# A change to a kernel

A Trainium2 kernel in raw Bass for eight cores. Each change is traced through the code before it is run; then its result is given, and at the end why.

## The inputs

From the reference program:

~~~python
kernel_name = 'mk_macaron_d2_jaxref_r8_9ea596'
~~~

The reference program's inputs, by name, type and shape, before any split over the cores:

~~~text
L0_attn_x: float32 [32, 256, 128]
L0_attn_w_qkv: float32 [384, 128]
L0_attn_w_proj: float32 [128, 128]
L0_attn_b_proj: float32 [128]
L0_ffn_W_r: float32 [128, 128]
L0_ffn_W_k: float32 [128, 128]
L0_ffn_W_v: float32 [128, 128]
L0_ffn_mu_r: float32 [128]
L0_ffn_mu_k: float32 [128]
L1_attn_W_qkv: float32 [128, 3072]
L1_attn_b_qkv: float32 [3072]
L1_attn_W_out: float32 [1024, 128]
L1_attn_b_out: float32 [128]
L1_ffn_weight: float32 [128, 128]
L1_ffn_alpha: float32 [1]
L1_ffn_bias: float32 [128]
~~~

## The kernel

This version passes the check below. Parts that the changes do not touch are left out, as marked.

~~~python
from contextlib import ExitStack
import numpy as np
import concourse.bass as bass
import concourse.mybir as mybir
from concourse.bass_utils import run_bass_kernel_spmd
F32 = mybir.dt.float32
F32R = mybir.dt.float32r
ALU = mybir.AluOpType
ACT = mybir.ActivationFunctionType
AX_X = mybir.AxisListType.X
CORES = 8
BATCH, S, C = 32, 256, 128
NB = BATCH // CORES
P = 128
J = S // P
H, D = 16, 64
HD = H * D
PAIRS = H // 2
# ... lines 19 to 28 left out
HOPS_IN = (0.29, 0.13, 0.13, 0.13, 2.0)
LEAD, SLACK = (0.5, 0.25) + (0.0,) * 8, 0.4
RANK = (-1, -1, -1, -1) + (-1,) * 6
NEVER = 1e6
DVE_PIECES = (0, 1, 4, 5)
NORM, UPDATE = "dve", "dve"
# ... lines 35 to 40 stand in the diff
        eng.wait_ge(sem, value)
class Pair:
    def __init__(self, n):
# ... lines 44 to 49 stand in the diff
    def exists(self):
        return 0 <= self.n < NB * PAIRS
def macaron_kernel(nc, x_in, w_qkv0, w_proj0, b_proj0, W_r, W_k, W_v, mu_r, mu_k,
                   W_qkv1, b_qkv1, W_out1, b_out1, w_tern, alpha, bias_tern, pos_t, x_out):
    ctx = ExitStack()
    with ctx:
        def sb(name, shape, dt=F32):
            return ctx.enter_context(nc.sbuf_tensor(name, shape, dt))
        def sem(name):
            return ctx.enter_context(nc.semaphore(name))
        def sems(prefix, names):
            return {n: sem(f"{prefix}_{n}") for n in names.split()}
        x = sb("x", [P, NB, J, C])
        ident, ones = sb("ident", [P, P]), sb("ones", [P, P])
# ... lines 64 to 68 left out
        FR, FK, FV, WQ, WK, WV, WP, TW = range(8)
# ... lines 70 to 89 left out
        wqk_hi, wqk_lo = sb("wqk_hi", [P, 2, HD], F32R), sb("wqk_lo", [P, 2, HD], F32R)
        wvo_hi, wvo_lo = sb("wvo_hi", [P, H, C], F32R), sb("wvo_lo", [P, H, C], F32R)
        wout = sb("wout", [P, PAIRS, C])
        bqkv = sb("bqkv", [P, 3, PAIRS])
# ... lines 94 to 102 stand in the diff
        m_rows = sb("m_rows", [2 * J, 2, P], F32R)
        wvT = v1[:, 0, 0:PAIRS, 0:C]
        rden1 = sb("rden1", [P, 2, 2, J])
# ... lines 106 to 112 stand in the diff
            return ap.rearrange("p (j c) -> p j c", j=J)
        def in_order(ap):
            return ap.rearrange("c (p j) -> c j p", j=J)
        u = sems("setup", "consts_ready ident_zeroed x_loaded0 x_loaded ffn_w_loaded attn0_w_loaded tern_w_loaded "
# ... lines 117 to 123 stand in the diff
        N_CONSTS = 4
        MU_BANK, FR_BANK, FKV_BANK, ATTN0_BANK, TERN_BANK, BQKV_BANK = 2, 6, 3, 3, 3, 3
        def setup_sync(sp):
            sp.dma_start(x_flat[:, 0, :], xin_v[:, 0, :]).then_inc(u["x_loaded0"], 16)
# ... lines 128 to 139 left out
            sp.dma_start(bqkv_rows[:, :], b_qkv1.rearrange("(r c) -> r c", c=P)).then_inc(u["attn1_b_loaded"], 16)
            for half in range(2):
# ... lines 142 to 152 stand in the diff
            act.dma_start(w_raw[:, FK, :], W_k).then_inc(u["ffn_w_loaded"], 16)
        def setup_pool(pool):
            pool.memset(ident[:, :], 0.0).then_inc(u["ident_zeroed"], 1)
            pool.wait_ge(u["ident_zeroed"], 1)
            pool.affine_select(out=ident[:, :], in_=ident[:, :], compare_op=ALU.not_equal, fill=1.0, base=0,
                               pattern=[[-1, P]], channel_multiplier=1).then_inc(u["consts_ready"], 1)
# ... lines 159 to 168 stand in the diff
            pe.wait_ge(u["ffn_w_loaded"], 16 * 5)
            pe.transpose(banks[MU_BANK][:, 0:2], mu_rows[:, :], ident[0:2, 0:2]).then_inc(u["mu_ready"], 1)
            pe.transpose(banks[FR_BANK][:, 0:P], w_raw[:, FR, :], ident[:, :]).then_inc(u["ffn_wT_ready"], 1)
# ... lines 172 to 184 stand in the diff
            dve.tensor_scalar(mu[:, 2:4], banks[MU_BANK][:, 0:2], -1.0, 1.0, ALU.mult, ALU.add).then_inc(u["mu_ready"], 1)
# ... lines 186 to 196 left out
        def attn0_w_pe(pe):
# ... lines 198 to 200 left out
            for i, k in enumerate((WV, WP)):
                mm = pe.transpose(banks[ATTN0_BANK][:, (i + 1) * P:(i + 2) * P], w_raw[:, k, :], ident[:, :])
# ... lines 203 to 237 left out
            pool.tensor_scalar(btern_b[:, :], btern_b[:, :], 0.5, None, ALU.mult).then_inc(u["btern_ready"], 1)
        PIECE = 512
        PIECES = 2 * HD // PIECE
# ... lines 241 to 244 left out
            def run(act):
                cols, (hi, _) = w1_piece(i)
                act.wait_ge(u["attn1_w_loaded"], 16)
                act.copy(hi, w1_raw[:, cols]).then_inc(u["w1_hi"], 1)
            return run
        def w1_lo(i):
            def run(eng):
                cols, (hi, lo) = w1_piece(i)
                eng.wait_ge(u["w1_hi"], i + 1)
                eng.tensor_tensor(lo, w1_raw[:, cols], hi.bitcast(F32), ALU.subtract).then_inc(u["w1_lo"], 1)
            return run
        VO_BANK, HALF_PAIRS = 3, PAIRS // 2
# ... lines 257 to 260 left out
            def run(pe):
                pe.wait_ge(u["attn1_w_loaded"], 16)
                if half:
                    pe.wait_ge(u["vo_T"], half)
                else:
                    pe.wait_ge(u["bout_ready"], 1)
                for i in range(HALF_PAIRS):
                    at = 2 * HD + (half * HALF_PAIRS + i) * P
                    mm = pe.transpose(banks[VO_BANK][:, i * P:(i + 1) * P], w1_raw[:, at:at + P], ident[:, :])
                mm.then_inc(u["vo_turned"], 1)
            return run
        def vo_turned_act(half):
            def run(act):
                act.wait_ge(u["vo_turned"], half + 1)
                act.copy(wvT[:, half * HALF_PAIRS:(half + 1) * HALF_PAIRS, :],
                         banks[VO_BANK][:, :].rearrange("p (i c) -> p i c", c=P)).then_inc(u["vo_T"], 1)
            return run
        def vo_pe(i):
            def run(pe):
                half, par = divmod(i, 2)
                r = slice(par * D, (par + 1) * D)
                pe.wait_ge(u["attn1_b_loaded"], 16 * 4)
                pe.wait_ge(u["vo_T"], 2)
                if i:
                    pe.wait_ge(u["vo_lo"], i)
                for k in range(HALF_PAIRS):
                    mm = pe.matmul(banks[VO_BANK][:, k * P:(k + 1) * P], wvT[r, half * HALF_PAIRS + k, :],
                                   wout[r, half * HALF_PAIRS + k, :], start=True, stop=True)
                mm.then_inc(u["vo_ready"], 1)
            return run
        def vo_hi_act(i):
            def run(act):
                act.wait_ge(u["vo_ready"], i + 1)
                act.copy(wvo_hi[:, vo_heads(i), :], banks[VO_BANK][:, :].rearrange("p (h c) -> p h c", c=C)
                         ).then_inc(u["vo_hi"], 1)
            return run
        def vo_lo_dve(i):
            def run(dve):
                dve.wait_ge(u["vo_hi"], i + 1)
                dve.tensor_tensor(wvo_lo[:, vo_heads(i), :], banks[VO_BANK][:, :].rearrange("p (h c) -> p h c", c=C),
                                  wvo_hi[:, vo_heads(i), :].bitcast(F32), ALU.subtract).then_inc(u["vo_lo"], 1)
            return run
        VO_GROUPS = 4
# ... lines 304 to 325 left out
        LN = "stats moments var_ready rstd xn_ready t_ready"
# ... lines 327 to 444 left out
        def attn0_layer(at, q, before):
# ... lines 446 to 450 left out
            def pe(eng, step, s):
                A, B = CHAIN_BANKS[s][at]
# ... lines 453 to 494 left out
            def act(eng, step, s):
                A, B = CHAIN_BANKS[s][at]
# ... lines 497 to 620 left out
        t_d = sems("td", LN + " bias_added xT_ready y_ready updated")
        s_e = sems("se", LN + " x_hi_ready x_lo_ready")
        t_f = sems("tf", LN + " bias_added xT_ready y_ready updated")
# ... lines 624 to 636 stand in the diff
            return 7 if par and apart(t) else 6
        def on_dve(t, par):
            return par == 0 or t.pr == PAIRS - 1
        def added(n):
            return J * (n + 1 + (n + 1) // PAIRS)
        HALF = (slice(0, D), slice(D, P))
# ... lines 643 to 654 left out
        def misc_before(t, place):
            at = [use[:2] for use in MISC_USES].index((t.pr, place)) + len(MISC_USES) * t.b
            for before in range(at - 1, -1, -1):
                b, k = divmod(before, len(MISC_USES))
                _, _, what, part, back = MISC_USES[k]
# ... lines 660 to 676 stand in the diff
            if name in ("misc 0", "misc 1"):
# ... lines 678 to 692 left out
        HOPS = dict(zip(("pe", "act", "dve", "pool", "sp"), HOPS_IN))
# ... lines 694 to 701 left out
        def done(engine, name, n):
            return part_end.get((engine, name, n), NEVER) + HOPS[engine] if n >= 0 else 0.0
# ... lines 704 to 726 left out
        def part_ready(engine, name, t):
# ... lines 728 to 736 left out
            if name == "bias":
                return done("dve", "normalise", (b - 1) * PAIRS + NORMALISE_AT)
# ... lines 739 to 790 stand in the diff
                return done("pe", "weigh odd", n)
            if name == "divide odd":
                b_2, pr_2 = divmod(n - b - 2, PAIRS - 1)
# ... lines 794 to 807 stand in the diff
        chain_plan.append([(0, *planned) for planned in (
# ... lines 809 to 812 left out
        chain_plan.append([(i, *planned) for i in range(PIECES) for planned in (
            ("act", w1_hi_act(i), 0.59),
# ... lines 815 to 821 stand in the diff
                ("pe", vo_pe(i), 1.2), ("act", vo_hi_act(i), 0.59), ("dve", vo_lo_dve(i), 0.72))])
        for engine, *names in PARTS:
# ... lines 824 to 826 left out
        after = {(0, 1, "queries"): [(ATTN0_W, 0)], (0, 3, "project"): [(TERN_W, 0)],
                 (0, 3, "bias"): [(TERN_W, 0)], (TERN_W, 0, tern_w_pe): [(ATTN0_W, 0)],
                 (BIASES, 0, bqkv_pe): [(TERN_W, 0)], (VO, 0, chain_plan[VO][0][2]): [(BIASES, 0)], (3, AWAY, "turn"): [(2, END)]}
        chain_steps = {name: [] for name in ("pe", "act", "dve", "pool", "sp")}
        free = dict.fromkeys(chain_steps, 0.0)
        place, last = [0] * CHAINS, [None] * CHAINS
        ready = [*STARTS, *LOADED] + [0.0] * len(PARTS)
        ended, part_end, misc_end, pe_us = {}, {}, {}, []
        def passed(s, layer, step):
            return (layer, step) not in {planned[::2][:2] for planned in chain_plan[s][place[s]:]}
# ... lines 837 to 843 stand in the diff
            begin = max(free[engine], ready[s] + hop)
            if (s, layer, step) == (0, 0, "keys"):
                begin = max(begin, FIRST_WEIGHTS)
# ... lines 847 to 857 stand in the diff
                return RANK[s], s - LOOP
            return layer + STAGE.get(step, 0), IN_STEP[engine].index(step)
        while any(place[s] < len(chain_plan[s]) for s in range(CHAINS)):
            begins = {s: could_begin(s) for s in range(CHAINS) if place[s] < len(chain_plan[s])}
            soonest = min(begins, key=begins.get)
# ... lines 863 to 868 stand in the diff
            free[engine] = begin + us
            if engine == "pe":
# ... lines 871 to 878 left out
            if place[s] == len(chain_plan[s]) or chain_plan[s][place[s]][0] != layer:
                ended[s, layer] = begin + us
# ... lines 881 to 887 stand in the diff
        def keep_warm(pe, count):
# ... lines 889 to 904 left out
        def wait_o_read(eng, t, par):
            if par == 0 or t.pr == PAIRS - 1:
                wait(eng, q["x_added"], added(t.n - 1) + J * (par + 1) if t.n >= 0 else 0)
# ... lines 908 to 963 stand in the diff
                    if t.n == APART_FROM and par == 1:
                        eng.wait_ge(s_e["x_lo_ready"], NB)
# ... lines 966 to 970 left out
                for j in range(J):
                    for c in range(J):
                        mm = eng.matmul(o_head(t, par)[:, j, :], p1[:, t.slot, par, c, j * P:(j + 1) * P],
                                        v1[:, c, 2 * t.pr + par, :], start=(c == 0), stop=(c == J - 1))
                mm.then_inc(q["pv_ready"], 1)
            def misc(t, place):
# ... lines 977 to 1005 left out
                else:
                    eng.wait_ge(t_f["xT_ready"], b + 1)
                    for j in range(J):
                        mm = eng.matmul(halves(MISC)[:, j, :], xT[:, b, 1 + j * P:1 + (j + 1) * P], wT[:, TW, :],
# ... lines 1010 to 1037 stand in the diff
                if what == "values":
                    g, j = divmod(part, J)
                    eng.wait_ge(q["v_ready"], b * VG + part + 1)
                    wait(eng, q["pv_ready"], (b - 1) * H + (g + 1) * HG)
# ... lines 1042 to 1046 left out
            def divide_odd(t):
# ... lines 1048 to 1050 left out
                for j in range(J):
                    eng.activation(o_odd[:, k % 2, j, :], o_head(t, 1)[:, j, 0:C], ACT.Copy,
                                   scale=rden1[:, t.slot, 1, j:j + 1]).then_inc(q["odd_divided"], 1)
            def part(name, t):
# ... lines 1055 to 1084 stand in the diff
                eng.wait_ge(q["pv_ready"], 2 * t.n + par + 1)
                if par:
                    wait(eng, q["odd_divided"], J * (t.n - t.b - 1))
                eng.reciprocal(rden1[:, t.slot, par, :], o_head(t, par)[:, :, C]).then_inc(q["rden_ready"], 1)
# ... lines 1089 to 1096 left out
            def finish(b):
                eng.wait_ge(q["odd_added"], (PAIRS - 1) * (b + 1))
                eng.wait_ge(q["x_added"], added((b + 1) * PAIRS - 1))
                eng.tensor_tensor(x[:, b], x[:, b], odd_sum[:, b % 2], ALU.add).then_inc(q["updated"], 1)
# ... lines 1101 to 1138 stand in the diff
                    divide(t, int(name == "odd"))
                elif name == "finish":
                    finish(t.b - 1)
                elif name == "normalise":
# ... lines 1143 to 1163 stand in the diff
                    if t.pr == 0:
                        eng.wait_ge(u["bout_ready"], 1)
                        wait(eng, q["updated"], t.b - 1)
# ... lines 1167 to 1176 left out
                    eng.wait_ge(t_f["bias_added"], t.b - 1)
# ... lines 1178 to 1196 stand in the diff
                    b = t.b - 2
# ... lines 1198 to 1211 left out
        def _(pe):
            pe.wait_ge(u["consts_ready"], N_CONSTS)
            setup_pe(pe)
            run_chains(pe, "pe", attn1_pe(pe))
# ... lines 1216 to 1227 stand in the diff
          'L1_ffn_weight', 'L1_ffn_alpha', 'L1_ffn_bias']
# ... lines 1229 to 1235 left out
def build_program(arrays):
    nc = bass.Bass("TRN2", target_bir_lowering=False)
    args = [nc.dram_tensor(name, shape, dt, kind="ExternalInput").ap() for name, shape, dt in arrays]
    args.append(nc.dram_tensor("out", (NB, S, C), F32, kind="ExternalOutput").ap())
# ... lines 1240 to 1249 left out
~~~

## The check

Each version is built for the chip and then run in the instruction-level simulator with its race detector on. The run must end, and the outputs must be finite and agree with the reference within bounds. A version can fail by a data race, a semaphore race, a deadlock, NaN or inf, wrong values, a read of memory that it has not written, or a refusal by the build. The simulator fills memory that was never written with NaN and refuses most reads of bytes that still belong to an earlier tile.

## Change 1, to the kernel above

~~~diff
--- before.py
+++ after.py
@@ -35,6 +35,8 @@
 WARM_GAP, WARM_SHARE = 0.3, 0.6
 AWAY = 2
 SIDE = True
+SLOTS = 4
+SWITCH, STICK = 0.14, 0.5
 APART_FROM = 14
 def wait(eng, sem, value):
     if value > 0:
@@ -44,6 +46,7 @@
         self.n = n
         self.b, self.pr = divmod(n, PAIRS)
         self.slot = n % 2
+        self.at = n % SLOTS
     def back(self, lag):
         return Pair(self.n - lag)
     @property
@@ -94,9 +97,8 @@
         bqk = bqkv[:, 0:2]
         pos = sb("pos", [P, S])
         x_hi, x_lo = sb("x_hi", [P, NB, S], F32R), sb("x_lo", [P, NB, S], F32R)
-        qk_parts = sb("qk_parts", [P, 2, 4, PAIRS, S], F32R)
-        q_twice, k_ones = qk_parts[:, :, 0], qk_parts[:, :, 1]
-        k_parts, q_rest = qk_parts[:, :, 2], qk_parts[:, :, 3]
+        q_hi, q_lo, k_hi, k_lo = (sb(n, [P, SLOTS, S], F32R) for n in ("q_hi", "q_lo", "k_hi", "k_lo"))
+        max_at, max_row = sb("max_at", [P, P], F32R), sb("max_row", [P, 2, S], F32R)
         k_sum = sb("k_sum", [P, 2, S])
         v1 = sb("v1", [P, J, H, VW])
         nm1 = sb("nm1", [P, 2, 2 * J])
@@ -106,7 +108,13 @@
         o_odd, odd_sum = sb("o_odd", [P, 2, J, C]), sb("odd_sum", [P, 2, J, C])
         w1_raw = sb("w1_raw", [P, 3 * HD])
         p1 = w1_raw[:, 0:4 * J * S].rearrange("p (s h c q) -> p s h c q", s=2, h=2, c=J)
-        banks = [ctx.enter_context(nc.psum_tensor(f"bank{i}", [P, 512], F32)) for i in range(8)]
+        def bank(name, width=1):
+            return ctx.enter_context(nc.psum_tensor(name, [P, 512 * width], F32))
+        bank0, bank12, bank3, bank45, bank6, bank7 = (
+            bank(name, width) for name, width in (("bank0", 1), ("bank12", 2), ("bank3", 1), ("bank45", 2),
+                                                  ("bank6", 1), ("bank7", 1)))
+        banks = [bank0, bank12[:, 0:512], bank12[:, 512:1024], bank3, bank45[:, 0:512], bank45[:, 512:1024],
+                 bank6, bank7]
         def halves(b, w=C):
             return banks[b][:, 0:J * w].rearrange("p (j c) -> p j c", j=J)
         def two(ap):
@@ -117,7 +125,7 @@
                           "bias_loaded attn1_w_loaded attn1_b_loaded mu_ready ffn_wT_ready ffn_w_ready "
                           "attn0_wT_ready attn0_w_ready tern_abs tern_sum tern_chain tern_wT_ready tern_w_ready "
                           "vo_turned vo_T vo_ready vo_hi vo_lo btern_ready bqkv_T_ready bqk_ready bv_rows_ready bout_ready "
-                          "w1_hi w1_lo attn1_zeroed ones_rows v_ones")
+                          "w1_hi w1_lo max_at_zeroed max_at_ready v_ones")
         xin_v = x_in.rearrange("b (p j) c -> p b (j c)", j=J)
         xout_v = x_out.rearrange("b (p j) c -> p b (j c)", j=J)
         x_flat = x[:, :, :, :].rearrange("p b j c -> p b (j c)")
@@ -142,11 +150,6 @@
                 sp.dma_start(pos[half * D:(half + 1) * D, :], pos_t).then_inc(u["attn1_b_loaded"], 16)
             sp.dma_start(wout[:, :, :], W_out1.rearrange("(i p) e -> p i e", p=P)).then_inc(u["attn1_b_loaded"], 16)
             sp.dma_start(w1_raw[:, :], W_qkv1[:, :]).then_inc(u["attn1_w_loaded"], 16)
-            sp.wait_ge(u["attn1_zeroed"], 4)
-            sp.wait_ge(u["consts_ready"], N_CONSTS)
-            for par, row in ((0, D), (1, 0)):
-                sp.dma_start(k_ones[row:row + 1, par].bitcast(F32).rearrange("o i (h c) -> o (i h) c", c=P),
-                             ones[0:PAIRS * J, :]).then_inc(u["ones_rows"], 16)
         def setup_act_loads(act):
             for row, m in ((0, mu_r), (1, mu_k)):
                 act.dma_start(mu_rows[row:row + 1, :], m.rearrange("(o c) -> o c", o=1)).then_inc(u["ffn_w_loaded"], 16)
@@ -159,10 +162,14 @@
             pool.memset(ones[:, :], 1.0).then_inc(u["consts_ready"], 1)
             pool.memset(minus_half[:, :], -0.5).then_inc(u["consts_ready"], 1)
             pool.memset(xT[:, :, 0:1], 0.0).then_inc(u["consts_ready"], 1)
-        def zeros_pool(par):
-            def run(pool):
-                pool.memset(k_ones[:, par].bitcast(F32), 0.0).then_inc(u["attn1_zeroed"], 1)
-            return run
+        def max_rows_pool(pool):
+            pool.memset(max_at[:, :].bitcast(F32), 0.0).then_inc(u["max_at_zeroed"], 1)
+            pool.memset(max_row[:, :, :].bitcast(F32), 0.0).then_inc(u["max_at_ready"], 1)
+            pool.wait_ge(u["max_at_zeroed"], 1)
+            pool.wait_ge(u["max_at_ready"], 1)
+            for row in (0, D):
+                pool.memset(max_at[row:row + 1, :].bitcast(F32), 1.0).then_inc(u["max_at_ready"], 1)
+            pool.wait_ge(u["max_at_ready"], 3)
         def setup_pe(pe):
             for _ in range(WARM_UP):
                 pe.transpose(banks[MU_BANK][:, 0:P], ident[:, :], ident[:, :])
@@ -172,13 +179,6 @@
             for i, k in enumerate((FK, FV)):
                 mm = pe.transpose(banks[FKV_BANK][:, i * P:(i + 1) * P], w_raw[:, k, :], ident[:, :])
             mm.then_inc(u["ffn_wT_ready"], 1)
-        def zeros_dve(dve):
-            dve.memset(q_rest[:, 0].bitcast(F32), 0.0).then_inc(u["attn1_zeroed"], 1)
-        def zeros_act(act):
-            act.wait_ge(u["consts_ready"], N_CONSTS)
-            act.activation(q_rest[:, 1].rearrange("p i (h c) -> p (i h) c", c=P),
-                           ones[:, :].unsqueeze(1).to_broadcast([P, PAIRS * J, P]), ACT.Copy,
-                           scale=0.0).then_inc(u["attn1_zeroed"], 1)
         def setup_dve(dve):
             dve.wait_ge(u["mu_ready"], 1)
             dve.tensor_copy(mu[:, 0:2], banks[MU_BANK][:, 0:2]).then_inc(u["mu_ready"], 1)
@@ -624,13 +624,12 @@
         layer_sems = (f_a, a_b, f_c, t_d, s_e)
         layers = (ffn_layer(0, f_a, None), attn0_layer(1, a_b, f_a), ffn_layer(2, f_c, a_b), tern_layer(3, t_d, f_c),
                   split_layer(4, s_e, t_d))
-        q = sems("b", "k_ready q_ready q_hi_ready q_lo_ready k_sum_ready k_hi_ready k_lo_ready v_ready v_copied "
+        q = sems("b", "qk_ready q_hi_ready q_lo_ready k_sum_ready k_hi_ready k_lo_ready v_ready v_copied "
                       "max_scored max_ready mT_ready mT_copied scores_ready exp_ready pv_ready rden_ready x_added "
                       "odd_divided odd_added updated")
         m_placed = [sem(f"b_m_placed{i}") for i in range(2)]
-        again_placed = [sem(f"b_again_placed{i}") for i in range(PAIRS)]
         stored = sem("x_stored")
-        Q_BANK, K_BANK, MAX_BANK, MISC, S_BANK = 0, 1, 2, 3, (4, 5)
+        QK_BANK, MAX_BANK, MISC, S_BANK = 0, (1, 2), 3, (4, 5)
         def apart(t):
             return t.n >= APART_FROM
         def o_bank(t, par):
@@ -660,17 +659,17 @@
                 if in_misc(what, b - back):
                     return what, part, b - back
             return None
-        STAGE = {"keys": 0, "queries": 0, "sums": 0, "split keys": 0, "split queries": 0, "rest of keys": 0,
-                 "rest of queries": 1, "place again": 1, "maxima 0": 3, "maxima 1": 3, "turn maxima": 3,
-                 "turned maxima": 3, "place maxima": 3, "scores 0": 5, "scores 1": 5, "exp 0": 5, "exp 1": 5,
+        STAGE = {"project": 0, "sums": 0, "split keys": 0, "split queries": 0, "rest of keys": 0,
+                 "rest of queries": 0, "maxima": 3, "turn maxima": 3,
+                 "turned maxima": 3, "place maxima": 3, "scores": 5, "exp": 5,
                  "weigh even": 5, "weigh odd": 6, "even": 6, "odd": 6, "divide odd": 6, "add odd": 6}
-        PART_US = {("pe", "maxima"): 0.236, ("pe", "weigh"): 0.9, ("pe", "scores"): 0.475, ("pe", "keys"): 0.354,
-                   ("pe", "queries"): 0.354, ("pe", "turn"): 0.11,
-                   ("act", "exp"): 0.59, ("act", "turned"): 0.27, ("act", "split"): 0.86, ("act", "misc"): 0.59,
-                   ("dve", "rest"): 0.96, ("dve", "maxima"): 0.69, ("dve", "even"): 0.9, ("dve", "odd"): 0.15, ("act", "divide"): 0.6, ("pool", "add"): 0.75,
-                   ("dve", "finish"): 1.3, ("dve", "sums"): 0.48,
+        PART_US = {("pe", "maxima"): 0.25, ("pe", "weigh"): 0.9, ("pe", "scores"): 0.97, ("pe", "project"): 0.71,
+                   ("pe", "turn"): 0.11,
+                   ("act", "exp"): 1.0, ("act", "turned"): 0.27, ("act", "split"): 0.38, ("act", "misc"): 0.59,
+                   ("dve", "rest"): 0.48, ("dve", "maxima"): 1.22, ("dve", "even"): 0.9, ("dve", "odd"): 0.15,
+                   ("act", "divide"): 0.6, ("pool", "add"): 0.75, ("dve", "finish"): 1.3, ("dve", "sums"): 0.48,
                    ("dve", "normalise"): 0.72, ("dve", "tern"): 0.42,
-                   ("pool", "rest"): 1.6, ("pool", "deviation"): 1.05, ("pool", "bias"): 0.75, ("sp", "place"): 0.9,
+                   ("pool", "rest"): 0.75, ("pool", "deviation"): 1.05, ("pool", "bias"): 0.75, ("sp", "place"): 0.9,
                    ("sp", "store"): 0.5}
         MISC_US = {"values": 0.71, "tern turn": 0.25, "tern project": 0.45}
         def has_part(engine, name, t):
@@ -739,52 +738,45 @@
             if name == "store":
                 return done("dve", "misc 0", n)
             loaded = ended.get((b, END), NEVER) + HOPS["dve"]
-            if name == "keys":
-                return max(loaded, done("dve", "sums", n - 1), ended.get((SPLITS, PIECES - 1), NEVER) + HOPS["dve"])
-            if name == "queries":
-                return max(loaded, done("dve", "rest of queries", n - 1), ended.get((SPLITS, PIECES - 1), NEVER) + HOPS["dve"])
+            if name == "project":
+                return max(loaded, done("dve", "sums", n - 1), done("dve", "rest of queries", n - 1),
+                           ended.get((SPLITS, PIECES - 1), NEVER) + HOPS["dve"])
             if name == "sums":
-                return max(done("pe", "keys", n), done("pool", "rest of keys", n - 2), done("act", "split keys", n - 2),
-                           ended.get((BIASES, 0), NEVER))
+                return max(done("act", "split queries", n), done("pool", "rest of keys", n - 2),
+                           done("act", "split keys", n - 2))
             if name == "split keys":
-                return max(done("dve", "sums", n), done("pe", "scores 1", n - PAIRS))
+                return max(done("dve", "sums", n), done("pe", "scores", n - SLOTS))
             if name == "rest of keys":
                 return done("act", "split keys", n)
             if name == "split queries":
-                return max(done("pe", "queries", n), done("pe", "scores 1", n - PAIRS))
+                return max(done("pe", "project", n), done("pe", "scores", n - SLOTS), ended.get((BIASES, 0), NEVER))
             if name == "rest of queries":
                 return done("act", "split queries", n)
-            if name == "place again":
-                return max(done("act", "split queries", n), done("act", "split keys", n))
-            if name == "maxima 0" and engine == "pe":
-                return max(done("pool", "rest of keys", n), done("sp", "place again", n),
-                           done("act", "turned maxima", n - 1))
-            if name == "maxima 1" and engine == "pe":
-                return done("dve", "maxima 0", n)
-            if engine == "dve" and name[:6] == "maxima":
-                return max(done("pe", name, n), done("pe", "turn maxima", n - 2))
+            if name == "maxima" and engine == "pe":
+                return max(done("act", "split keys", n), done("act", "turned maxima", n - 1))
+            if name == "maxima":
+                return max(done("pe", "maxima", n), done("pe", "turn maxima", n - 2))
             if name == "turn maxima":
-                return done("dve", "maxima 1", n)
+                return done("dve", "maxima", n)
             if name == "turned maxima":
                 return max(done("pe", "turn maxima", n), done("sp", "place maxima", n - 2))
             if name == "place maxima":
-                return done("act", "turned maxima", n)
-            if name[:6] == "scores":
+                return max(done("act", "turned maxima", n), done("pe", "scores", n - 2))
+            if name == "scores":
                 first = [] if n else [ended.get((1, END), NEVER) + HOPS["dve"], ended.get((3, AWAY - 1), NEVER) + HOPS["dve"]]
                 return max([done("sp", "place maxima", n), done("dve", "rest of queries", n),
-                            done("act", "exp" + name[6:], n - 1)] + first)
-            if name[:3] == "exp":
-                return max(done("pe", "scores" + name[3:], n),
-                           done("pe", "weigh odd" if name[-1] == "1" else "weigh even", n - 2))
+                            done("pool", "rest of keys", n), done("act", "exp", n - 1)] + first)
+            if name == "exp":
+                return max(done("pe", "scores", n), done("pe", "weigh odd", n - 2))
             if name == "weigh even":
                 free_at = done("dve", "even", n - 1) if n > APART_FROM else odd_done(n - 1)
-                return max(done("act", "exp 0", n), free_at, ended.get((VO, VO_GROUPS), NEVER),
+                return max(done("act", "exp", n), free_at, ended.get((VO, VO_GROUPS), NEVER),
                            misc_done("act", ("values", J * (t.pr // PG) + J - 1, b)))
             if name == "weigh odd":
                 free_at = odd_done(n - 1) if apart(t) else done("dve", "even", n)
                 if n == APART_FROM:
                     free_at = max(free_at, *(ended.get((s, END), NEVER) + HOPS["dve"] for s in range(NB)))
-                return max(done("act", "exp 1", n), free_at)
+                return max(done("act", "exp", n), free_at)
             if name == "even":
                 return done("pe", "weigh even", n)
             if name == "odd":
@@ -794,14 +786,14 @@
                 return max(done("dve", "odd", n), done("pool", "add odd", b_2 * PAIRS + pr_2))
             return done("act", "divide odd", n)
         ATTN0_W, TERN_W, SPLITS, BIASES, ZEROS, VO = range(NB, NB + 6)
-        PARTS = [("pe", "maxima 0", "maxima 1", "turn maxima"), ("pe", "weigh even", "weigh odd"),
-                 ("pe", "misc 0", "misc 1"), ("pe", "scores 0", "scores 1"), ("pe", "keys"), ("pe", "queries"),
-                 ("act", "misc 0", "misc 1"), ("act", "divide odd"), ("act", "exp 0", "exp 1"), ("act", "turned maxima"),
+        PARTS = [("pe", "maxima", "turn maxima"), ("pe", "weigh even", "weigh odd"),
+                 ("pe", "misc 0", "misc 1"), ("pe", "scores"), ("pe", "project"),
+                 ("act", "misc 0", "misc 1"), ("act", "divide odd"), ("act", "exp"), ("act", "turned maxima"),
                  ("act", "split queries"), ("act", "split keys"),
-                 ("dve", "rest of queries"), ("dve", "maxima 0", "maxima 1"), ("dve", "even", "odd"),
+                 ("dve", "rest of queries"), ("dve", "maxima"), ("dve", "even", "odd"),
                  ("dve", "misc 0", "finish", "normalise"), ("dve", "sums"),
                  ("pool", "rest of keys"), ("pool", "add odd"), ("pool", "bias", "deviation"),
-                 ("sp", "place again"), ("sp", "place maxima"), ("sp", "store")]
+                 ("sp", "place maxima"), ("sp", "store")]
         LOOP = NB + 6
         CHAINS = LOOP + len(PARTS)
         chain_plan = [[(at, *planned) for at, layer in enumerate(layers) for planned in layer["plan"][s]] for s in range(NB)]
@@ -815,7 +807,7 @@
             ("dve", w1_lo(i), 0.75, SIDE) if i in DVE_PIECES else ("pool", w1_lo(i), 1.3, SIDE))])
         chain_plan.append([(0, *planned) for planned in (
             ("pe", bqkv_pe, 0.1), ("act", bqkv_act, 0.2), ("pe", bv_rows_pe, 1.8), ("dve", bout_dve, 0.3))])
-        chain_plan.append([(par, "pool", zeros_pool(par), 1.8) for par in range(2)] + [(2, "pool", v_ones_pool, 0.3)])
+        chain_plan.append([(0, "pool", max_rows_pool, 0.9), (1, "pool", v_ones_pool, 0.3)])
         chain_plan.append([(0, *planned) for half in range(2) for planned in (
             ("pe", vo_turn_pe(half), 0.45), ("act", vo_turned_act(half), 0.59))] + [
             (1 + i, *planned) for i in range(VO_GROUPS) for planned in (
@@ -837,7 +829,7 @@
         def could_begin(s):
             layer, engine, step = chain_plan[s][place[s]][:3]
             if s >= LOOP:
-                return max(free[engine], part_ready(engine, step, Pair(layer)))
+                return max(free[engine], part_ready(engine, step, Pair(layer))) + (SWITCH if rows(s) and not in_rows[0] else 0.0)
             if 0 < s < NB and place[s - 1] < len(chain_plan[s - 1]) and not passed(s - 1, layer, step):
                 return NEVER
             hop = 0.0 if last[s] is None else HOPS[last[s]]
@@ -847,11 +839,13 @@
             for chain, at in after.get((s, layer, step), ()):
                 begin = max(begin, ended.get((chain, at), NEVER) + HOPS["dve"])
             return begin
-        IN_STEP = dict(pe=("maxima 0", "weigh odd", "misc 0", "maxima 1", "scores 0", "scores 1", "keys", "queries",
-                           "turn maxima", "misc 1", "weigh even"),
-                       act=("misc 0", "exp 0", "exp 1", "divide odd", "turned maxima", "split queries", "misc 1", "split keys"),
-                       dve=("rest of queries", "maxima 0", "maxima 1", "even", "odd", "misc 0", "finish", "normalise", "sums"),
-                       pool=("rest of keys", "add odd", "bias", "deviation"), sp=("place again", "place maxima", "store"))
+        IN_STEP = dict(pe=("turn maxima", "maxima", "scores", "weigh odd", "misc 0", "project", "misc 1", "weigh even"),
+                       act=("misc 0", "split queries", "turned maxima", "exp", "divide odd", "split keys", "misc 1"),
+                       dve=("sums", "rest of queries", "maxima", "even", "odd", "misc 0", "finish", "normalise"),
+                       pool=("rest of keys", "add odd", "bias", "deviation"), sp=("place maxima", "store"))
+        in_rows = [False]
+        def rows(s):
+            return s >= LOOP and chain_plan[s][place[s]][1:3] in (("pe", "maxima"), ("pe", "scores"))
         def order(s):
             layer, engine, step = chain_plan[s][place[s]][:3]
             if s < LOOP:
@@ -863,6 +857,11 @@
             engine = chain_plan[soonest][place[soonest]][1]
             s = min((s for s in begins if chain_plan[s][place[s]][1] == engine
                      and begins[s] <= begins[soonest] + (LEAD[s] if s < LOOP else SLACK)), key=order)
+            together = [k for k in begins if in_rows[0] and rows(k) and begins[k] <= begins[soonest] + STICK]
+            if engine == "pe" and together:
+                s = min(together, key=order)
+            if engine == "pe":
+                in_rows[0] = rows(s)
             begin = begins[s]
             layer, engine, step, us, *side = chain_plan[s][place[s]]
             chain_steps[engine].append((begin, s, layer, step))
@@ -881,7 +880,7 @@
         warm = {}
         at, seen = 0.0, False
         for k, (begin, s, layer, step) in enumerate(chain_steps["pe"]):
-            seen = seen or (s >= LOOP and step == "maxima 0")
+            seen = seen or (s >= LOOP and step == "maxima")
             if k and not seen and begin - at > WARM_GAP:
                 warm[k] = int((begin - at - WARM_GAP) * WARM_SHARE / 0.11)
             at = begin + pe_us[k]
@@ -908,56 +907,60 @@
             else:
                 wait(eng, q["odd_divided"], J * (t.n - t.b) + J if t.n >= 0 else 0)
         def attn1_pe(eng):
-            def project(t, z):
+            def project(t):
                 if t.pr == 0:
                     eng.wait_ge(s_e["x_lo_ready"], t.b + 1)
                 if t.n == 0:
                     eng.wait_ge(u["w1_lo"], PIECES)
-                wait(eng, q["k_sum_ready"] if z else q["q_lo_ready"], t.n if z else 2 * t.n)
+                wait(eng, q["k_sum_ready"], t.n)
+                wait(eng, q["q_lo_ready"], t.n)
                 cols = slice(t.pr * P, (t.pr + 1) * P)
-                out = banks[K_BANK if z else Q_BANK][:, 0:S]
-                eng.matmul(out, wqk_hi[:, z, cols], x_hi[:, t.b, :], start=True, stop=False)
-                eng.matmul(out, wqk_hi[:, z, cols], x_lo[:, t.b, :], start=False, stop=False)
-                eng.matmul(out, wqk_lo[:, z, cols], x_hi[:, t.b, :], start=False,
-                           stop=True).then_inc(q["k_ready"] if z else q["q_ready"], 1)
-            def row_max(t, par):
-                if t.n == 0 and par == 0:
+                for z in range(2):
+                    out = halves(QK_BANK, S)[:, z, :]
+                    eng.matmul(out, wqk_hi[:, z, cols], x_hi[:, t.b, :], start=True, stop=False)
+                    eng.matmul(out, wqk_hi[:, z, cols], x_lo[:, t.b, :], start=False, stop=False)
+                    mm = eng.matmul(out, wqk_lo[:, z, cols], x_hi[:, t.b, :], start=False, stop=True)
+                mm.then_inc(q["qk_ready"], 1)
+            def row_max(t):
+                if t.n == 0:
                     eng.wait_ge(u["mu_ready"], 3)
-                    eng.wait_ge(u["attn1_zeroed"], 4)
-                    eng.wait_ge(u["ones_rows"], 16 * 2)
-                if par == 0:
-                    eng.wait_ge(again_placed[t.pr], 32 * (t.b + 1))
-                    eng.wait_ge(q["k_lo_ready"], 2 * (t.n + 1))
-                    wait(eng, q["mT_copied"], t.n)
-                else:
-                    eng.wait_ge(q["max_ready"], 2 * t.n + 1)
+                    eng.wait_ge(s_e["x_lo_ready"], 1)
+                eng.wait_ge(q["q_hi_ready"], t.n + 1)
+                eng.wait_ge(q["k_hi_ready"], t.n + 1)
+                wait(eng, q["mT_copied"], t.n)
                 for j in range(J):
-                    mm = eng.matmul(halves(MAX_BANK, S)[:, j, :], q_twice[:, par, t.pr, j * P:(j + 1) * P],
-                                    k_parts[:, par, t.pr, :], start=True, stop=True)
-                mm.then_inc(q["max_scored"], 1)
+                    for par, r in enumerate(HALF):
+                        mm = eng.matmul(halves(MAX_BANK[par], S)[:, j, :], q_hi[r, t.at, j * P:(j + 1) * P],
+                                        k_hi[r, t.at, :], start=True, stop=True)
+                        if j == J - 1:
+                            mm.then_inc(q["max_scored"], 1)
             def turn_maxima(t):
-                eng.wait_ge(q["max_ready"], 2 * (t.n + 1))
-                eng.transpose(banks[MAX_BANK][0:2 * J, 0:P], nm1[:, t.slot, :], ident[:, :]).then_inc(q["mT_ready"], 1)
-            def scores(t, par):
-                if t.n == 0 and par == 0:
+                eng.wait_ge(q["max_ready"], t.n + 1)
+                eng.transpose(banks[MAX_BANK[0]][0:2 * J, 0:P], nm1[:, t.slot, :], ident[:, :]).then_inc(q["mT_ready"], 1)
+            def scores(t):
+                if t.n == 0:
                     eng.wait_ge(s_e["x_lo_ready"], 2)
-                elif t.n == 0:
                     eng.wait_ge(layer_sems[AWAY - 1]["updated"], NB)
-                if par == 0:
-                    eng.wait_ge(m_placed[t.slot], 32 * (t.n // 2 + 1))
-                    eng.wait_ge(q["q_lo_ready"], 2 * (t.n + 1))
-                wait(eng, q["exp_ready"], 2 * t.n + par - 1)
+                    eng.wait_ge(u["max_at_ready"], 3)
+                eng.wait_ge(m_placed[t.slot], 32 * (t.n // 2 + 1))
+                eng.wait_ge(q["q_lo_ready"], t.n + 1)
+                eng.wait_ge(q["k_lo_ready"], t.n + 1)
+                wait(eng, q["exp_ready"], t.n)
                 for c in range(J):
                     keys = slice(c * P, (c + 1) * P)
-                    out = halves(S_BANK[par], S)[:, c, :]
-                    eng.matmul(out, k_parts[:, par, t.pr, keys], q_twice[:, par, t.pr, :], start=True, stop=False)
-                    mm = eng.matmul(out, k_ones[:, par, t.pr, keys], q_rest[:, par, t.pr, :], start=False, stop=True)
-                mm.then_inc(q["scores_ready"], 1)
+                    terms = ((k_hi[:, t.at, keys], q_hi[:, t.at, :]), (k_lo[:, t.at, keys], q_hi[:, t.at, :]),
+                             (k_hi[:, t.at, keys], q_lo[:, t.at, :]), (max_at[:, :], max_row[:, t.slot, :]))
+                    for i, (k_part, q_part) in enumerate(terms):
+                        for par, r in enumerate(HALF):
+                            mm = eng.matmul(halves(S_BANK[par], S)[:, c, :], k_part[r], q_part[r], start=(i == 0),
+                                            stop=(i == len(terms) - 1))
+                            if c == J - 1 and i == len(terms) - 1:
+                                mm.then_inc(q["scores_ready"], 1)
             def weigh(t, par):
                 if t.n == 0 and par == 0:
                     eng.wait_ge(s_e["x_lo_ready"], 2)
                     eng.wait_ge(u["v_ones"], 1)
-                eng.wait_ge(q["exp_ready"], 2 * t.n + par + 1)
+                eng.wait_ge(q["exp_ready"], t.n + 1)
                 if par == 0 and t.pr % PG == 0:
                     eng.wait_ge(q["v_copied"], t.b * VG + J * (t.pr // PG + 1))
                 if apart(t):
@@ -1010,28 +1013,26 @@
                                         start=True, stop=True)
                     mm.then_inc(t_f["y_ready"], 1)
             def part(name, t):
-                if name in ("maxima 0", "maxima 1"):
-                    row_max(t, int(name[-1]))
+                if name == "maxima":
+                    row_max(t)
                 elif name == "turn maxima":
                     turn_maxima(t)
-                elif name == "keys":
-                    project(t, 1)
-                elif name == "queries":
-                    project(t, 0)
+                elif name == "project":
+                    project(t)
                 elif name in ("misc 0", "misc 1"):
                     misc(t, int(name[-1]))
-                elif name in ("scores 0", "scores 1"):
-                    scores(t, int(name[-1]))
+                elif name == "scores":
+                    scores(t)
                 elif name == "weigh even":
                     weigh(t, 0)
                 elif name == "weigh odd":
                     weigh(t, 1)
             return part
         def attn1_act(eng):
-            def exp(t, par):
-                eng.wait_ge(q["scores_ready"], 2 * t.n + par + 1)
-                wait(eng, q["pv_ready"], 2 * (t.n - 2) + par + 1)
-                eng.activation(p1[:, t.slot, par, :, :], halves(S_BANK[par], S), ACT.Exp,
+            def exp(t):
+                eng.wait_ge(q["scores_ready"], 2 * (t.n + 1))
+                wait(eng, q["pv_ready"], 2 * (t.n - 1))
+                eng.activation(p1[:, t.slot, :, :, :].rearrange("p h c q -> p (h c q)"), bank45[:, :], ACT.Exp,
                                scale=ATTN1_SCALE).then_inc(q["exp_ready"], 1)
             def misc(t, place):
                 what, part, b = misc_use(t, place)
@@ -1055,30 +1056,24 @@
                 if name == "turned maxima":
                     eng.wait_ge(q["mT_ready"], t.n + 1)
                     wait(eng, m_placed[t.slot], 32 * (t.n // 2))
-                    eng.copy(m_rows[:, t.slot, :], banks[MAX_BANK][0:2 * J, 0:P]).then_inc(q["mT_copied"], 1)
+                    eng.copy(m_rows[:, t.slot, :], banks[MAX_BANK[0]][0:2 * J, 0:P]).then_inc(q["mT_copied"], 1)
                 elif name in ("misc 0", "misc 1"):
                     misc(t, int(name[-1]))
-                elif name in ("exp 0", "exp 1"):
-                    exp(t, int(name[-1]))
+                elif name == "exp":
+                    exp(t)
                 elif name == "divide odd":
                     divide_odd(t)
                 elif name == "split keys":
-                    if t.n == 0:
-                        eng.wait_ge(u["attn1_zeroed"], 4)
                     eng.wait_ge(q["k_sum_ready"], t.n + 1)
-                    wait(eng, q["scores_ready"], 2 * (t.n - PAIRS + 1))
-                    for par in range(2):
-                        r = HALF[par]
-                        eng.copy(k_ones[r, par, t.pr, :], k_sum[r, t.slot, :]).then_inc(q["k_hi_ready"], 1)
+                    wait(eng, q["scores_ready"], 2 * (t.n - SLOTS + 1))
+                    eng.copy(k_hi[:, t.at, :], k_sum[:, t.slot, :]).then_inc(q["k_hi_ready"], 1)
                 elif name == "split queries":
                     if t.n == 0:
                         eng.wait_ge(u["bqk_ready"], 1)
-                    eng.wait_ge(q["q_ready"], t.n + 1)
-                    wait(eng, q["scores_ready"], 2 * (t.n - PAIRS + 1))
-                    for par in range(2):
-                        r = HALF[par]
-                        eng.activation(q_twice[r, par, t.pr, :], banks[Q_BANK][r, 0:S], ACT.Identity,
-                                       bias=bqk[r, 0, t.pr:t.pr + 1]).then_inc(q["q_hi_ready"], 1)
+                    eng.wait_ge(q["qk_ready"], t.n + 1)
+                    wait(eng, q["scores_ready"], 2 * (t.n - SLOTS + 1))
+                    eng.activation(q_hi[:, t.at, :], halves(QK_BANK, S)[:, 0, :], ACT.Identity,
+                                   bias=bqk[:, 0, t.pr:t.pr + 1]).then_inc(q["q_hi_ready"], 1)
             return part
         def attn1_dve(eng):
             def divide(t, par):
@@ -1101,38 +1096,32 @@
                 eng.wait_ge(q["updated"], b + 1)
                 ln_stats(eng, t_f, b)
                 ln_moments(eng, t_f, b)
-            def reduce(t, par):
-                eng.wait_ge(q["max_scored"], 2 * t.n + par + 1)
+            def reduce(t):
+                eng.wait_ge(q["max_scored"], 2 * (t.n + 1))
                 wait(eng, q["mT_ready"], t.n - 1)
-                eng.tensor_reduce(nm1[:, t.slot, par * J:(par + 1) * J], halves(MAX_BANK, S), AX_X, ALU.max,
+                eng.tensor_reduce(nm1[:, t.slot, :], bank12[:, :].rearrange("p (i k) -> p i k", k=S), AX_X, ALU.max,
                                   negate=True).then_inc(q["max_ready"], 1)
             def tern_update(b):
                 eng.wait_ge(t_f["y_ready"], b + 1)
                 eng.wait_ge(t_f["bias_added"], b + 1)
                 eng.tensor_tensor(x[:, b], x[:, b], halves(MISC), ALU.add).then_inc(t_f["updated"], 1)
             def part(name, t):
-                if name in ("maxima 0", "maxima 1"):
-                    reduce(t, int(name[-1]))
+                if name == "maxima":
+                    reduce(t)
                 elif name == "rest of queries":
-                    if t.n == 0:
-                        eng.wait_ge(u["attn1_zeroed"], 4)
-                    for par in range(2):
-                        r = HALF[par]
-                        eng.wait_ge(q["q_hi_ready"], 2 * t.n + par + 1)
-                        eng.scalar_tensor_tensor(out=q_rest[r, par, t.pr, :], in0=banks[Q_BANK][r, 0:S],
-                                                 scalar=bqk[r, 0, t.pr:t.pr + 1],
-                                                 in1=q_twice[r, par, t.pr, :].bitcast(F32),
-                                                 op0=ALU.add, op1=ALU.subtract).then_inc(q["q_lo_ready"], 1)
+                    eng.wait_ge(q["q_hi_ready"], t.n + 1)
+                    eng.scalar_tensor_tensor(out=q_lo[:, t.at, :], in0=halves(QK_BANK, S)[:, 0, :],
+                                             scalar=bqk[:, 0, t.pr:t.pr + 1], in1=q_hi[:, t.at, :].bitcast(F32),
+                                             op0=ALU.add, op1=ALU.subtract).then_inc(q["q_lo_ready"], 1)
                 elif name == "misc 0":
                     tern_update(t.b - 2)
                 elif name == "sums":
                     if t.n == 0:
-                        eng.wait_ge(u["bqk_ready"], 1)
                         eng.wait_ge(u["attn1_b_loaded"], 16 * 4)
-                    eng.wait_ge(q["k_ready"], t.n + 1)
-                    wait(eng, q["k_lo_ready"], 2 * (t.n - 1))
-                    wait(eng, q["k_hi_ready"], 2 * (t.n - 1))
-                    eng.scalar_tensor_tensor(out=k_sum[:, t.slot, :], in0=banks[K_BANK][:, 0:S],
+                    eng.wait_ge(q["q_hi_ready"], t.n + 1)
+                    wait(eng, q["k_lo_ready"], t.n - 1)
+                    wait(eng, q["k_hi_ready"], t.n - 1)
+                    eng.scalar_tensor_tensor(out=k_sum[:, t.slot, :], in0=halves(QK_BANK, S)[:, 1, :],
                                              scalar=bqk[:, 1, t.pr:t.pr + 1], in1=pos[:, :], op0=ALU.add,
                                              op1=ALU.add).then_inc(q["k_sum_ready"], 1)
                 elif name in ("even", "odd"):
@@ -1143,21 +1132,17 @@
                     ln_normalise(eng, t_f, t.b - 1)
             return part
         def rest_of_keys(eng, t):
-            for par in range(2):
-                r = HALF[par]
-                eng.wait_ge(q["k_hi_ready"], 2 * t.n + par + 1)
-                wait(eng, q["k_lo_ready"], 2 * t.n + par)
-                eng.tensor_tensor(k_parts[r, par, t.pr, :], k_sum[r, t.slot, :],
-                                  k_ones[r, par, t.pr, :].bitcast(F32), ALU.subtract).then_inc(q["k_lo_ready"], 1)
+            eng.wait_ge(q["k_hi_ready"], t.n + 1)
+            wait(eng, q["scores_ready"], 2 * (t.n - SLOTS + 1))
+            eng.tensor_tensor(k_lo[:, t.at, :], k_sum[:, t.slot, :], k_hi[:, t.at, :].bitcast(F32),
+                              ALU.subtract).then_inc(q["k_lo_ready"], 1)
         def attn1_pool(eng):
             def part(name, t):
-                splits = 2 * min(t.n + 1, NB * PAIRS)
                 if name == "rest of keys":
                     if t.n == 0:
-                        for made, value in (("attn1_zeroed", 4), ("btern_ready", 1), ("w1_lo", PIECES)):
+                        for made, value in (("btern_ready", 1), ("w1_lo", PIECES)):
                             eng.wait_ge(u[made], value)
                     rest_of_keys(eng, t)
-                    eng.wait_ge(q["k_lo_ready"], splits)
                 elif name == "add odd":
                     k = t.n - t.b
                     eng.wait_ge(q["odd_divided"], J * (k + 1))
@@ -1178,19 +1163,13 @@
             return part
         def attn1_sync(eng):
             def part(name, t):
-                if name == "place again":
-                    for par in range(2):
-                        r, o = HALF[par], HALF[1 - par]
-                        eng.wait_ge(q["q_hi_ready"], 2 * t.n + par + 1)
-                        eng.wait_ge(q["k_hi_ready"], 2 * t.n + par + 1)
-                        eng.dma_start(qk_parts[o, par, 0:3:2, t.pr, :].bitcast(F32),
-                                      qk_parts[r, par, 0:2, t.pr, :].bitcast(F32)
-                                      ).then_inc(again_placed[t.pr], 16)
-                elif name == "place maxima":
+                if name == "place maxima":
                     eng.wait_ge(q["mT_copied"], t.n + 1)
-                    for par, row in ((0, D), (1, 0)):
-                        eng.dma_start(q_rest[row:row + 1, par, t.pr, :].bitcast(F32)
-                                      .rearrange("o (j p) -> o j p", j=J),
+                    wait(eng, q["scores_ready"], 2 * (t.n - 1))
+                    if t.n == 0:
+                        eng.wait_ge(u["max_at_ready"], 3)
+                    for par, row in enumerate((0, D)):
+                        eng.dma_start(max_row[row:row + 1, t.slot, :].bitcast(F32).rearrange("o (j p) -> o j p", j=J),
                                       m_rows[par * J:(par + 1) * J, t.slot, :].bitcast(F32)
                                       ).then_inc(m_placed[t.slot], 16)
                 elif name == "store":
@@ -1216,12 +1195,10 @@
         @block.scalar
         def _(act):
             setup_act_loads(act)
-            zeros_act(act)
             setup_act(act)
             run_chains(act, "act", attn1_act(act))
         @block.vector
         def _(dve):
-            zeros_dve(dve)
             run_chains(dve, "dve", attn1_dve(dve))
 INPUTS = ['L0_attn_x', 'L0_attn_w_qkv', 'L0_attn_w_proj', 'L0_attn_b_proj', 'L0_ffn_W_r', 'L0_ffn_W_k', 'L0_ffn_W_v',
           'L0_ffn_mu_r', 'L0_ffn_mu_k', 'L1_attn_W_qkv', 'L1_attn_b_qkv', 'L1_attn_W_out', 'L1_attn_b_out',
~~~

### Trace

**Step 1. Hunks in order.**
- Constants: `SLOTS`, `SWITCH`, `STICK`; `Pair.at = n % 4`.
- `qk_parts` is replaced by `q_hi, q_lo, k_hi, k_lo` [P,4,S], `max_at` [P,P] and `max_row` [P,2,S].
- PSUM: two-bank tensors `bank12`, `bank45`; `banks` is now a mixed list.
- Semaphores: `attn1_zeroed`, `ones_rows`, `again_placed` go; `max_at_zeroed`, `max_at_ready` come; `k_ready`/`q_ready` become `qk_ready`.
- Setup: ones-row DMAs and zero fills on Act, DVE and Pool go; `max_rows_pool` comes.
- `QK_BANK` 0, `MAX_BANK` (1,2).
- Planner: STAGE, PART_US, `part_ready`, PARTS, ZEROS chain, IN_STEP, `rows`, stickiness.
- PE: `project`, `row_max`, `turn_maxima`, `scores`, `weigh`.
- Act: one `exp`, `split keys`, `split queries`. DVE: one `reduce`, `rest of queries`, `sums`. Pool: `rest_of_keys`. SP: `place again` gone, `place maxima` into `max_row`.

**Step 2. Space and layout.** SBUF loses 2·4·8·256·4 = 65536 B and gains 16384 + 512 + 2048 B. PSUM widths 1+2+1+2+1+1 make 8 banks. `bank12[:, 0:512]` is an AP that is sliced again, as `x_flat` already is.

**Step 3. Max rows.** Pool zeroes `max_at` (zeroed = 1) and `max_row` (ready = 1), waits for both, then fills rows 0 and 64 with 1.0 (ready = 3). The wait for 1 is issued before the other increments, so no other increment can meet it. PE and SP wait for 3 at n=0. The last term gives out[key,q] = `max_row[row,q]`, since other rows of each half are zero. Every byte that is read has been written.

**Step 4. Bank 0.** `project` writes q to columns 0:256 and k to 256:512. The second group's `start=True` clears the bank's bits, but the first group is complete. Act reads q after `qk_ready >= n+1`. Could DVE `sums` collide with Act there? It waits `q_hi_ready >= n+1`, so Act is finished. `rest of queries` waits the same. Project 1 waits `k_sum_ready` 1 and `q_lo_ready` 1, so both DVE reads are over; project 31 waits 31 and 31.

**Step 5. Banks 1 and 2.** `row_max` sends rows 0–63 to bank 1 and rows 64–127 to bank 2. The Trainium skill's PSUM page forbids different row tiles in one bank at once; each has its own here. The reduce waits `max_scored >= 2(n+1)`. The turn writes bank 1 after `max_ready >= n+1`, and Act copies it after `mT_ready`. Row_max n+1 waits `mT_copied >= n+1`, which covers bank 1 and, through `max_ready`, bank 2. First use: bank 1 was the keys bank, guarded by `x_lo_ready` 1; that wait is now explicit. Bank 2 keeps `mu_ready` 3. `keep_warm` is left out; its trips stop at the first "maxima".

**Step 6. Reduce order.** `(i k)` over 1024 columns gives i = par·2 + j, so `nm1[:, slot, par*J+j]`. The transpose puts these in rows 0..3, and `place maxima` takes rows par·2..par·2+1 to partition 0 or 64, with queries at j·128+p. This is right. DVE overwrites `nm1` slot 0 at n=2 after `mT_ready >= 1`.

**Step 7. Scores and exp.** Even goes to bank 4 with rows 0–63, odd to bank 5. For c=0 each bank has four terms, start only on the first; c=1 starts once c=0 has ended. The sum is k_hi·q_hi + k_lo·q_hi + k_hi·q_lo − max. `scores_ready` rises by 2 per pair, and exp waits 2(n+1). Its input column is par·512 + c·256 + q, and p1 is (h c q): same order. Exp 2 waits `pv_ready` 2, exp 31 waits 60, so the old p1 slot is consumed. Scores n waits `exp_ready` n. The max now comes from hi parts only; it is a shift that the division cancels.

**Step 8. Four slots.** At n=4 (at=0) Act writes `q_hi` and `k_hi` after `scores_ready >= 2`. Scores 0 waited `q_lo_ready` 1 and `k_lo_ready` 1, so DVE and Pool have finished reading the hi parts, and row_max 0 precedes through the maxima path. `q_lo` 4 follows `q_hi_ready` 5, hence scores 0. `k_lo` waits `scores_ready` 2 directly. At n=31 the value is 56, scores 27. `k_sum` slot reuse at n=2 waits `k_hi_ready` 1 and `k_lo_ready` 1.

**Step 9. Maxima DMAs.** Place 2 waits `scores_ready >= 2`, so `max_row` slot 0 has been read. Scores 2 waits `m_placed[0]` 64. Can pair 4's increments arrive early and fill that count? Place 4 waits for scores 2, so no. Turned 2 waits 32 before it rewrites `m_rows` slot 0.

**Step 10. Removed waits.** `zeros_act` held Act's `consts_ready` wait. `setup_act` is left out, so any constant it reads cannot be judged from the print. SP's `consts_ready` wait served the ones DMA only. `bqk_ready` leaves `sums`, but `q_hi_ready` follows Act's wait on it. `attn1_b_loaded` stays in `sums` for `pos`.

**Step 11. Could the planned orders deadlock?** Each real wait needs an earlier planned partner. Project: sums n−1, rest n−1. Split queries: project n, scores n−4, BIASES. Sums: split queries n, rest and split of keys n−2. Maxima: split keys n, turned n−1. Scores: place n, both rests, exp n−1. Place: scores n−2. Exp: weigh odd n−2. All present. `max_at_ready` is not modelled, but the ZEROS chain has rank −1 and depends on nothing of the loop; its entry in `LOADED` is not printed. Pool's `btern_ready` wait follows BIASES, which follows TERN_W. `together` holds only PE entries within 0.5 of the soonest, so no NEVER entry slips in. Every IN_STEP tuple names every part of its engine.

**Step 12. Operand rules.** K=64 slices start at 0 or 64 on both operands. DVE instructions take one PSUM input. Pool touches SBUF only. A DVE or Act read across two banks is allowed on trn2 by the Trainium skill's advanced-details page. `k_part[r]` indexes the partition dimension of an AP.

**Step 13. Weighing.** No printed line yields a fault. The riskiest new access is the shared bank 0 read by Act and DVE, closed by `eng.wait_ge(q["q_hi_ready"], t.n + 1)` in `sums`. Residual risk lies in left-out lines (`setup_act`, `keep_warm`, planner helpers) and in builder rules. The forecast is that it passes.

Verdict before the run: it passes the check (chance of passing: 80 in 100).

### Result

The version passed the check.

## Why change 1 passed

A near version failed with a data race:

~~~text
RaceCondition: Serialization hazard (Pool instruction with Q7 core 4 writing SBUF partitions 64-79 then Pool instruction with Q7 core 0 writing SBUF partitions 64-79): the earlier instruction is Pool instruction #15 and engine Pool is only synchronized with Pool instructions through #14 when the current instruction issues; two Q7 cores both reading, or both writing, the same 16 SBUF partitions at the same time can corrupt data and hang the Pool engine (seen on trn2 hardware). Make the Pool engine wait for the earlier instruction's completion before it issues the current one.
Earlier instruction:
[cut]
~~~

From that version to this one:

~~~diff
--- before.py
+++ after.py
@@ -167,6 +167,8 @@
             pool.memset(max_row[:, :, :].bitcast(F32), 0.0).then_inc(u["max_at_ready"], 1)
             pool.wait_ge(u["max_at_zeroed"], 1)
+            pool.wait_ge(u["max_at_ready"], 1)
             for row in (0, D):
                 pool.memset(max_at[row:row + 1, :].bitcast(F32), 1.0).then_inc(u["max_at_ready"], 1)
+            pool.wait_ge(u["max_at_ready"], 3)
         def setup_pe(pe):
             for _ in range(WARM_UP):
~~~

The fragile place is `max_rows_pool`. Both full memsets start at partition 0, so Q7 core 4 writes partitions 64-79. The fill of `max_at[row:row + 1, :]` with row `D` = 64 starts at partition 64, so core 0 serves 64-79. Per the Trainium skill's GPSIMD page, consecutive Pool instructions are no barrier between cores. The message adds that two cores writing the same 16 partitions at the same time is a hazard; it sets no condition on the addresses.

The near version waited only on `max_at_zeroed`. That covered the `max_at` memset (likely Pool #14) but not the `max_row` memset (likely #15), which is the earlier instruction in the message. The later one is likely the row-64 fill. Row 0 starts at partition 0, so core 0 serves 0-15 in both instructions.

`pool.wait_ge(u["max_at_ready"], 1)` closes this: before the fills only the `max_row` memset increments that semaphore. `pool.wait_ge(u["max_at_ready"], 3)` holds later Pool instructions until both fills are done, since one that starts at partition 0 and reaches partition 64 would meet the reverse pair. No run shows the version with only one of the two waits (not run).

The attention pipeline's new ordering (bank 0, four slots, `max_row`) also holds on the printed waits.

On a chip. No chip run of this version is shown, and a pass in the simulator leaves that open.

The trace in hindsight. The forecast was right. Step 3 came nearest: it counted `max_at_ready` to 1 and then 3 correctly, but treated the waits as ordering for bytes that are read. It did not see that they keep core 4 and core 0 apart on partitions 64-79. Step 12 checked Pool only with "Pool touches SBUF only", and step 13 put the main risk in bank 0, so the reason for the two added waits was missed. Steps 5, 10 and 11 rested on left-out lines (`keep_warm`, `setup_act`, `LOADED`). The simulator pass settles those doubts for this build only.

To carry over. When Pool instructions with different start partitions are added back to back, map each one's Q7 cores to partitions from its own start.
